# A change to a kernel

A Trainium2 kernel in raw Bass. Each change is traced through the code before it is run; then its result is given, and at the end why.

## The inputs

From the reference program:

~~~python
kernel_name = 'mk_seq_postln_d1_jaxref_r8_995574'
_drawn_inputs = setup_inputs
def setup_inputs(seed: int=0):
    np.random.seed(seed)
    _w = jnp.asarray
    def _L0_attn_setup():
        import jax, jax.numpy as jnp
        import numpy as np
        B, S, DM = (2, 256, 256)
        H, KVH, HD = (16, 4, 128)
        REP = H // KVH
        ROPE_BASE = 10000.0
        EPS = 1e-06
        def _rope_tables(seq_len, dim):
            inv_freq = 1.0 / ROPE_BASE ** (jnp.arange(0, dim, 2, dtype=jnp.float32) / dim)
            t = jnp.arange(seq_len, dtype=jnp.float32)
            freqs = jnp.outer(t, inv_freq)
            emb = jnp.concatenate([freqs, freqs], -1)
            return (jnp.cos(emb), jnp.sin(emb))
        def _rotate_half(x):
            d = x.shape[-1] // 2
            return jnp.concatenate([-x[..., d:], x[..., :d]], axis=-1)
        key = jax.random.key(seed)
        k0, k1, k2, k3, k4 = jax.random.split(key, 5)
        w = lambda k, o, i: jax.random.normal(k, (o, i), jnp.float32) * (1.0 / np.sqrt(i))
        return {'x': jax.random.normal(k0, (B, S, DM), jnp.float32), 'Wq': w(k1, H * HD, DM), 'Wk': w(k2, KVH * HD, DM), 'Wv': w(k3, KVH * HD, DM), 'Wo': w(k4, DM, H * HD)}
    _L0_attn_in = _L0_attn_setup()
    def _L0_ffn_setup():
        import jax, jax.numpy as jnp
        import numpy as np
        D_MODEL = 256
        HIDDEN = int(2 * D_MODEL * 4 / 3)
        def ternary_quant(w):
            s = jnp.mean(jnp.abs(w))
            q = jnp.clip(jnp.round(w / s), -1.0, 1.0) * s
            return w + jax.lax.stop_gradient(q - w)
        key = jax.random.key(seed)
        k0, k1, k2, k3 = jax.random.split(key, 4)
        x = jax.random.normal(k0, (4, 512, D_MODEL), dtype=jnp.float32)
        std_in = 1.0 / np.sqrt(D_MODEL)
        std_h = 1.0 / np.sqrt(HIDDEN)
        w1 = jax.random.uniform(k1, (HIDDEN, D_MODEL), jnp.float32, -std_in, std_in)
        w3 = jax.random.uniform(k2, (HIDDEN, D_MODEL), jnp.float32, -std_in, std_in)
        w2 = jax.random.uniform(k3, (D_MODEL, HIDDEN), jnp.float32, -std_h, std_h)
        return {'x': x, 'w1': w1, 'w3': w3, 'w2': w2}
    _L0_ffn_in = _L0_ffn_setup()
    _d = {'L0_attn_x': _L0_attn_in['x'], 'L0_attn_Wq': _L0_attn_in['Wq'], 'L0_attn_Wk': _L0_attn_in['Wk'], 'L0_attn_Wv': _L0_attn_in['Wv'], 'L0_attn_Wo': _L0_attn_in['Wo'], 'L0_ffn_w1': _L0_ffn_in['w1'], 'L0_ffn_w3': _L0_ffn_in['w3'], 'L0_ffn_w2': _L0_ffn_in['w2']}
    _x0 = _d['L0_attn_x']
    _d['L0_attn_x'] = jax.random.normal(jax.random.fold_in(jax.random.key(seed), 1), (1, 1024, 256), dtype=_x0.dtype)
    del _x0
    return _d
def setup_inputs(seed=0):
    import zlib
    import numpy as np
    out = dict(_drawn_inputs(seed))
    spreads = {}
    factors = {}
    for name, (base, spread) in spreads.items():
        noise = np.random.default_rng([zlib.crc32(name.encode()), seed]).standard_normal(out[name].shape)
        drawn = base * np.exp(spread * noise) if base else spread * noise
        out[name] = jnp.asarray(drawn.astype(out[name].dtype))
    for name, factor in factors.items():
        out[name] = (out[name] * factor).astype(out[name].dtype)
    return out
~~~

## The kernel

This version passes the check below. Parts that the changes do not touch are left out, as marked.

~~~python
from contextlib import ExitStack
import numpy as np
import concourse.bass as bass
from concourse import mybir
P = 128
F32 = mybir.dt.float32
F32R = mybir.dt.float32r
ALU = mybir.AluOpType
ACT = mybir.ActivationFunctionType
S, DM = 1024, 256
HEADS, KV_HEADS, HD = 16, 4, 128
REP = HEADS // KV_HEADS
HIDDEN = int(2 * DM * 4 / 3)
ROPE_BASE = 10000.0
DEN_EPS = 1e-6
LN_EPS = 1e-5
CHUNKS = S // P
KT = DM // P
GROUPS = KV_HEADS
GW = REP * HD
VW = HD + 1
VS = HD + 2
HALF = HD // 2
HALVES = 2
HALF_S = S // HALVES
TILES = HALF_S // P
HC = -(-HIDDEN // P)
HW = HIDDEN // HC + 1
HID = [min(HW, HIDDEN - j * HW) for j in range(HC)]
ROPE_W = HALF + HD
PIECE = KT * GW
LOOP = 4
FFN_LOOP = 12
class Stage:
    def __init__(self, sem, per, whole):
        self.sem, self.step, self.whole = sem, whole // per, whole
    def done(self, base, k=0):
        return base + self.whole + (k + 1) * self.step
def build(nc, x_seq, x_t, wq_t, wk_t, wv_t, wo_t, w1_t, w3_t, w2_t, tables, out):
    with ExitStack() as ctx:
        def sb(name, shape, dt=F32):
            return ctx.enter_context(nc.sbuf_tensor(name, shape, dt))
        def sem(name):
            return ctx.enter_context(nc.semaphore(name))
        def stage(name, per=1, whole=LOOP):
            return Stage(sem(name), per, whole)
# ... lines 47 to 51 left out
        xt_all = sb("xt_all", [P, KT, S])
        raw = sb("raw", [P, 3 * PIECE])
# ... lines 54 to 65 left out
        slots = [raw[:, i * PIECE:(i + 1) * PIECE] for i in range(3)]
# ... lines 67 to 102 left out
        ones = sb("ones", [P, P])
        wsum = sb("wsum", [P, 4])
# ... lines 105 to 115 left out
        ps = ctx.enter_context(nc.psum_tensor("ps", [P, 8, 512], F32))
        proj_ps = [ps[:, 0, :], ps[:, 1, :]]
        turn_ps = ps[:, 2, :]
        score_ps = ps[:, 3, :]
# ... lines 120 to 125 left out
        s_const = sem("first_tables_loaded")
        s_rope = sem("other_tables_loaded")
        s_xt0 = sem("first_xt_loaded")
        s_xt = sem("other_xt_loaded")
        s_x = sem("x_loaded")
        s_w = [sem(f"weight_slot_loaded{i}") for i in range(len(slots))]
        s_ffn = sem("ffn_weights_loaded")
        s_set = sem("buffers_set")
        s_whi = sem("weight_high_split")
        v_wlo = sem("weight_low_split_by_dve")
        g_wlo = sem("weight_low_split_by_pool")
        p_k = stage("k_projected")
        p_v = stage("v_projected")
        p_q = stage("q_projected", GROUPS)
# ... lines 140 to 146 left out
        p_sum = sem("weight_sums_ready")
        a_x = stage("x_high_split")
        a_q = stage("q_exp_relu", GROUPS)
# ... lines 150 to 152 left out
        a_v = stage("v_copied")
        a_at = stage("attn_high_split", GROUPS)
        a_x1 = stage("x1_high_split")
        a_abs = sem("weights_summed")
        v_x = stage("x_low_split")
        v_kr = stage("k_multiplied")
        v_qr = stage("q_multiplied", GROUPS)
        v_kf = stage("kf_ready")
        v_kt = stage("kt_low_split")
        v_qf = stage("qf_ready", GROUPS)
        v_pr = stage("probs_ready", GROUPS)
# ... lines 164 to 174 left out
        v_scale = sem("weight_scales_ready")
# ... lines 176 to 196 left out
        s_out = sem("out_stored")
        C6, C7 = (CHUNKS - 2) * LOOP, (CHUNKS - 1) * LOOP
        H0, H1 = 0, FFN_LOOP
        def start_at_one_round(eng, *stages):
            for st in stages:
                eng.sem_inc(st.sem, st.whole)
        def ends(inst, st):
            inst.then_inc(st.sem, st.step)
        def before(c, g):
            return (c, g - 1) if g else (c - LOOP, GROUPS - 1)
        UNITS = ["k", 0, "v", 1, 2, 3]
        IN_SLOT = [["k", 0], ["v", 1], [2], [3]]
        ROTATED_IN_SLOT = [["k", 0], [1], [2], [3]]
        PRODUCTS = {"k": 0, 0: 1, 1: 0, 2: 1, 3: 0}
        wd = {"k": wk_t, "v": wv_t}
        srcs = []
        for u in UNITS:
            src = wd[u] if u in wd else wq_t[:, u * GW:(u + 1) * GW]
            srcs.append(src.rearrange("(k p) n -> p k n", p=P))
        for g in range(GROUPS):
            srcs.append(wo_t[g * GW:(g + 1) * GW, :].rearrange("(h p) n -> p h n", p=P))
        NW, NU = len(srcs), len(UNITS)
        BY_POOL = [2, 5, 6, 8]
        BY_DVE = [i for i in range(NW) if i not in BY_POOL]
        def raw_piece(i):
            return slots[i % len(slots)].rearrange("p (k n) -> p k n", k=srcs[i].shape[1])
        def split_piece(i):
            if i < NU:
                return w_hi_u[:, i], w_lo_u[:, i]
            g = i - NU
            return wo_hi[:, REP * g:REP * (g + 1), :], wo_lo[:, REP * g:REP * (g + 1), :]
        def wait_low_split(eng, i):
            if i in BY_POOL:
                eng.wait_ge(g_wlo, BY_POOL.index(i) + 1)
            else:
                eng.wait_ge(v_wlo, BY_DVE.index(i) + 1)
        def bank(u):
            return proj_ps[UNITS.index(u) % 2]
        def rows_of(c):
            return bass.ds(c * (P // LOOP), P)
        def r2(half, s):
            b = [kf[0], kf[1], probs, attn][half // FFN_LOOP * 2 + s // 2]
            return b[:, (s % 2) * DM:(s % 2 + 1) * DM]
        block = ctx.enter_context(nc.Block())
        @block.sync
        def _(sp):
            xt_src = x_t.rearrange("(k p) s -> p k s", p=P)
            early = 2 * P + ROPE_W
            def load_piece(i):
                if i >= len(slots):
                    wait_low_split(sp, i - len(slots))
                sp.dma_start(raw_piece(i), srcs[i]).then_inc(s_w[i % len(slots)], 16)
            sp.dma_start(xt_all[:, :, 0:P], xt_src[:, :, 0:P]).then_inc(s_xt0, 16)
            load_piece(0)
            sp.dma_start(const[:, 0:early], tables[:, 0:early]).then_inc(s_const, 16)
            for i in range(1, NU):
                load_piece(i)
            sp.dma_start(xt_all[:, :, P:], xt_src[:, :, P:]).then_inc(s_xt, 16)
            sp.dma_start(const[:, early:], tables[:, early:]).then_inc(s_rope, 16)
            for i in range(NU, NW):
                load_piece(i)
            sp.dma_start(x_all[:, :, :], x_seq.rearrange("(c p) d -> p c d", p=P)).then_inc(s_x, 16)
            for i in range(3, len(slots)):
                wait_low_split(sp, i)
            kn = "p (k n) -> p k n"
            sp.dma_start(raw1.rearrange(kn, k=KT), w1_t.rearrange("(k p) n -> p k n", p=P)).then_inc(s_ffn, 16)
            sp.dma_start(raw3.rearrange(kn, k=KT), w3_t.rearrange("(k p) n -> p k n", p=P)).then_inc(s_ffn, 16)
            full = (HC - 1) * HW
            sp.dma_start(raw2[0:HW, 0:(HC - 1) * DM].rearrange("p (j n) -> p j n", n=DM),
                         w2_t[0:full, :].rearrange("(j p) n -> p j n", p=HW)).then_inc(s_ffn, 16)
            sp.dma_start(raw2[0:HID[-1], (HC - 1) * DM:], w2_t[full:HIDDEN, :]).then_inc(s_ffn, 16)
            for half in (H0, H1):
                for s in range(TILES):
                    sp.wait_ge(f_o.sem, f_o.done(half, s))
                    row = half // FFN_LOOP * TILES + s
                    sp.dma_start(out[row * P:(row + 1) * P, :], x_all[:, row, :]).then_inc(s_out, 16)
            sp.wait_ge(s_out, 16 * CHUNKS)
        @block.tensor
        def _(pe):
            start_at_one_round(pe, p_k, p_v, p_q, p_qt, p_kt, p_sc, p_o, p_at, p_y, p_x1t, f_h, f_y)
            def project(c, u):
                if u == "k":
                    pe.wait_ge(a_x.sem, a_x.done(c))
                    pe.wait_ge(v_x.sem, v_x.done(c))
                    pe.wait_ge(v_qr.sem, v_qr.done(c - LOOP, 2))
                elif u == 0:
                    pe.wait_ge(v_qr.sem, v_qr.done(c, -1))
                elif u == "v":
                    pe.wait_ge(v_kr.sem, v_kr.done(c))
                elif u == 1:
                    pe.wait_ge(v_qr.sem, v_qr.done(c, 0))
                elif u == 2:
                    pe.wait_ge(a_v.sem, a_v.done(c))
                else:
                    pe.wait_ge(v_qr.sem, v_qr.done(c, 1))
                hi, lo = split_piece(UNITS.index(u))
                parts = [(xc_lo, hi), (xc_hi, hi), (xc_hi, lo)]
                for k in range(KT):
                    for n, (xp, wp) in enumerate(parts):
                        last = nc.tensor.matmul(bank(u), xp[:, k, :], wp[:, k, :],
                                                start=(k == 0 and n == 0), stop=(k == KT - 1 and n == 2))
                ends(last, {"k": p_k, "v": p_v}.get(u, p_q))
            def turn_q(c, g):
                pe.wait_ge(g_q.sem, g_q.done(c, g))
                if g == 0:
                    pe.wait_ge(v_kt.sem, v_kt.done(c))
                else:
                    pe.wait_ge(a_q.sem, a_q.done(c, g - 1))
                for h in range(REP):
                    last = nc.tensor.transpose(turn_ps[:, h * P:(h + 1) * P],
                                               q_rot[g][:, h * HD:(h + 1) * HD], ident)
                ends(last, p_qt)
            def turn_k(c, par):
                pe.wait_ge(v_kf.sem, v_kf.done(c))
                pe.wait_ge(a_q.sem, a_q.done(c, -1))
                for g in range(GROUPS):
                    last = nc.tensor.transpose(turn_ps[:, g * P:(g + 1) * P],
                                               kf[par][:, g * HD:(g + 1) * HD], ident)
                ends(last, p_kt)
            def scores(c, g, par):
                pe.wait_ge(a_qh.sem, a_qh.done(c, g))
                pe.wait_ge(g_ql.sem, g_ql.done(c, g))
                pe.wait_ge(a_kt.sem, a_kt.done(c))
                pe.wait_ge(v_kt.sem, v_kt.done(c))
                pe.wait_ge(v_pr.sem, v_pr.done(c, g - 1))
                parts = [(kt_lo, q_hi), (kt_hi, q_hi), (kt_hi, q_lo)]
                for n, (kp, qp) in enumerate(parts):
                    last = nc.tensor.matmul(score_ps, kp[par][:, g * P:(g + 1) * P], qp[:, :],
                                            start=(n == 0), stop=(n == 2))
                ends(last, p_sc)
            def attend(c, g, par, no_state=False, last_chunk=False):
                pe.wait_ge(v_pr.sem, v_pr.done(c, g))
                pe.wait_ge(a_v.sem, a_v.done(c))
                if not last_chunk or g == 0:
                    pe.wait_ge(v_st.sem, v_st.done(c, g - 1))
                pe.wait_ge(v_at.sem, v_at.done(c, g - 1))
                for h in range(REP):
                    o = o_ps[:, h // 2, h % 2, 0:VW]
                    last = nc.tensor.matmul(o, probs[:, h * P:(h + 1) * P], v1[par][:, g, 0:VW],
                                            start=True, stop=no_state)
                    if not no_state:
                        last = nc.tensor.matmul(o, qf[g % 2][:, h * P:(h + 1) * P], state[:, g, 0:VW],
                                                start=False, stop=True)
                if not last_chunk:
                    last = nc.tensor.matmul(upd_ps, kf[par][:, g * HD:(g + 1) * HD],
                                            v1[par][:, g, 0:VW], start=True, stop=True)
                ends(last, p_o)
            def turn_attn(c, g):
                pe.wait_ge(v_at.sem, v_at.done(c, g))
                pe.wait_ge(v_al.sem, v_al.done(c, g - 1))
                if g == 1:
                    pe.wait_ge(v_xl.sem, v_xl.done(c - LOOP))
                for h in range(REP):
                    last = nc.tensor.transpose(at_ps[:, h * P:(h + 1) * P],
                                               attn[:, h * HD:(h + 1) * HD], ident)
                ends(last, p_at)
            def out_project(c, g):
                pe.wait_ge(v_al.sem, v_al.done(c, g))
                if g == 0:
                    pe.wait_ge(v_y.sem, v_y.done(c, -1))
                for h in range(REP):
                    hh = g * REP + h
                    parts = [(at_lo, wo_hi), (at_hi, wo_hi), (at_hi, wo_lo)]
                    for n, (ap, wp) in enumerate(parts):
                        last = nc.tensor.matmul(y_ps, ap[:, h * P:(h + 1) * P], wp[:, hh, :],
                                                start=(hh == 0 and n == 0),
                                                stop=(hh == HEADS - 1 and n == 2))
                if g == GROUPS - 1:
                    ends(last, p_y)
            def turn_x1(c):
                pe.wait_ge(v_x1.sem, v_x1.done(c))
                if c is C7:
                    pe.wait_ge(v_al.sem, v_al.done(c, GROUPS - 1))
                else:
                    pe.wait_ge(v_al.sem, v_al.done(c + LOOP, 0))
                for k in range(KT):
                    last = nc.tensor.transpose(at_ps[:, k * P:(k + 1) * P],
                                               x1c[:, k * P:(k + 1) * P], ident)
                ends(last, p_x1t)
            def hidden(half, j, pair):
                at = half // FFN_LOOP * HALF_S
                n = HID[j]
                for T, dst in zip((T1, T3), h_ps[pair]):
                    for k in range(KT):
                        for m, xp in enumerate([x1t_lo, x1t_hi]):
                            last = nc.tensor.matmul(dst[0:n, :], T[:, k, j * HW:j * HW + n],
                                                    xp[:, k, at:at + HALF_S],
                                                    start=(k == 0 and m == 0), stop=(k == KT - 1 and m == 1))
                ends(last, f_h)
            def down(half, j):
                pe.wait_ge(f_gl.sem, f_gl.done(half, j))
                n = HID[j]
                for s in range(TILES):
                    for m, gp in enumerate([g_lo, g_hi]):
                        last = nc.tensor.matmul(y2_ps[s], gp[0:n, j, s * P:(s + 1) * P], T2[0:n, j, :],
                                                start=(j == 0 and m == 0), stop=(j == HC - 1 and m == 1))
                ends(last, f_y)
            def slot(c, g, par, first=False, x1=True):
                turn_q(c, g + 1) if g < GROUPS - 1 else turn_q(c + LOOP, 0)
                scores(c, g, par)
                if not first:
                    turn_attn(*before(c, g))
                for u in IN_SLOT[g]:
                    project(c + LOOP, u)
                if g == 2:
                    turn_k(c + LOOP, 1 - par)
                attend(c, g, par, no_state=not x1)
                if not first:
                    out_project(*before(c, g))
                if g == 1 and x1:
                    turn_x1(c - LOOP)
            for i, u in enumerate(UNITS):
                wait_low_split(pe, i)
                project(0, u)
            pe.wait_ge(s_const, 16)
            pe.wait_ge(s_set, 1)
            turn_k(0, 0)
            turn_q(0, 0)
            slot(0, 0, 0, first=True, x1=False)
            wait_low_split(pe, NU)
            slot(0, 1, 0, x1=False)
            for i in range(NU + 1, NW):
                wait_low_split(pe, i)
            with pe.Fori(0, (CHUNKS // 2 - 2) * 2 * LOOP + 1, 2 * LOOP) as c:
                slot(c, 2, 0)
                slot(c, 3, 0)
                for g in range(GROUPS):
                    slot(c + LOOP, g, 1)
                slot(c + 2 * LOOP, 0, 0)
                slot(c + 2 * LOOP, 1, 0)
            slot(C6, 2, 0)
            pe.wait_ge(a_abs, 4)
            pe.wait_ge(v_pr.sem, v_pr.done(C6, 2))
            nc.tensor.matmul(score_ps[:, 0:4], ones[:, :], wsum[:, :], start=True, stop=True).then_inc(p_sum, 1)
            pe.wait_ge(v_scale, 2)
            slot(C6, 3, 0)
            for g in range(GROUPS):
                if g < GROUPS - 1:
                    turn_q(C7, g + 1)
                scores(C7, g, 1)
                turn_attn(*before(C7, g))
                if g:
                    pe.wait_ge(f_g.sem, f_g.done(H0, g - 2))
                    hidden(H0, g - 1, 0)
                attend(C7, g, 1, last_chunk=True)
                out_project(*before(C7, g))
                if g == 0:
                    pe.wait_ge(v_t, 2)
                    pe.wait_ge(v_qr.sem, v_qr.done(C7, 3))
                if g == 1:
                    turn_x1(C6)
            pe.wait_ge(f_g.sem, f_g.done(H0, 2))
            hidden(H0, 3, 0)
# ... lines 450 to 454 left out
            hidden(H0, 5, 0)
            pe.wait_ge(a_q.sem, a_q.done(C7, 3))
            pe.wait_ge(v_pr.sem, v_pr.done(C7, 3))
            pe.wait_ge(v_at.sem, v_at.done(C7, 3))
            pe.wait_ge(v_t, 4)
# ... lines 460 to 466 left out
            for j in range(HC):
                if j == 0:
                    pe.wait_ge(f_g.sem, f_g.done(H0, HC - 1))
                elif j == 1:
                    pe.wait_ge(v_y.sem, v_y.done(C7))
                else:
                    pe.wait_ge(f_g.sem, f_g.done(H1, j - 2))
                hidden(H1, j, j % 2)
# ... lines 475 to 480 left out
        @block.scalar
        def _(act):
            start_at_one_round(act, a_x, a_q, a_qh, a_k, a_kt, a_v, a_at, a_x1, f_th, f_gh, f_o)
            def copy(out_ap, in_ap):
                return nc.scalar.activation(out_ap, in_ap, ACT.Copy)
            def split_x(c):
                act.wait_ge(p_q.sem, p_q.done(c, -1))
                ends(copy(xc_hi[:, :, :], xt_all[:, :, rows_of(c)]), a_x)
            def split_weight(i):
                act.wait_ge(s_w[i % len(slots)], 16 * (i // len(slots) + 1))
                copy(split_piece(i)[0], raw_piece(i)).then_inc(s_whi, 1)
            def q_parts(c, g, k_follows=True):
                act.wait_ge(p_qt.sem, p_qt.done(c, g))
                if g == GROUPS - 1 and k_follows:
                    act.wait_ge(v_kf.sem, v_kf.done(c + LOOP))
                else:
                    act.wait_ge(v_qf.sem, v_qf.done(c, g - 1))
                nc.scalar.activation(q_exp[:, :], turn_ps, ACT.Exp)
                ends(nc.scalar.activation(q_relu[:, :], turn_ps, ACT.Relu), a_q)
            def q_high(c, g):
                act.wait_ge(v_qf.sem, v_qf.done(c, g))
                act.wait_ge(p_sc.sem, p_sc.done(c, g - 1))
                ends(copy(q_hi[:, :], qf[g % 2][:, :]), a_qh)
            def k_parts(c):
                act.wait_ge(g_k.sem, g_k.done(c))
                act.wait_ge(v_qf.sem, v_qf.done(c - LOOP, 2))
                nc.scalar.activation(k_exp[:, :], k_rot[:, :], ACT.Exp)
                ends(nc.scalar.activation(k_relu[:, :], k_rot[:, :], ACT.Relu), a_k)
            def copy_v(c, par):
                act.wait_ge(p_v.sem, p_v.done(c))
                act.wait_ge(p_o.sem, p_o.done(c - 2 * LOOP, GROUPS - 1))
                ends(copy(v1[par][:, :, 0:HD], bank("v").rearrange("p (g d) -> p g d", g=GROUPS)), a_v)
            def split_kt(c, par):
                act.wait_ge(p_kt.sem, p_kt.done(c))
                ends(copy(kt_hi[par][:, :], turn_ps), a_kt)
            def split_attn(c, g):
                act.wait_ge(p_at.sem, p_at.done(c, g))
                ends(copy(at_hi[:, :], at_ps), a_at)
            def split_x1(c):
                act.wait_ge(p_x1t.sem, p_x1t.done(c))
                ends(copy(x1t_hi[:, :, rows_of(c)],
                          at_ps[:, 0:DM].rearrange("p (k s) -> p k s", k=KT)), a_x1)
            def slot(c, g, par, first=False, x1=True, further=True):
                nxt = (c, g + 1) if g < GROUPS - 1 else (c + LOOP, 0)
                q_parts(*nxt)
                if not first:
                    split_attn(*before(c, g))
                q_high(*nxt)
                if g == 1:
                    k_parts(c + LOOP)
                    copy_v(c + LOOP, 1 - par)
                    if x1:
                        split_x1(c - LOOP)
                if g == 2:
                    split_kt(c + LOOP, 1 - par)
                if g == 3 and further:
                    split_x(c + 2 * LOOP)
# ... lines 538 to 544 left out
            def split_gate(half, j):
                n = HID[j]
                act.wait_ge(f_g.sem, f_g.done(half, j))
                if half == H1:
                    act.wait_ge(f_y.sem, f_y.done(H0, j))
                ends(copy(g_hi[0:n, j, :], gate[j % 2][0:n, :]), f_gh)
            def normalise(half):
                act.wait_ge(f_nb.sem, f_nb.done(half))
                for s in range(TILES):
                    row = half // FFN_LOOP * TILES + s
                    ends(nc.scalar.activation(x_all[:, row, :], r2(half, s), ACT.Identity,
                                              bias=shift2[:, s:s + 1], scale=rstd2[:, s:s + 1]), f_o)
            act.wait_ge(s_xt0, 16)
            split_x(0)
            for i in range(4):
                split_weight(i)
            k_parts(0)
            split_weight(4)
            act.wait_ge(s_set, 1)
            copy_v(0, 0)
            split_weight(5)
            split_kt(0, 0)
            act.wait_ge(v_kf.sem, v_kf.done(0))
            q_parts(0, 0)
            q_high(0, 0)
            split_weight(6)
            act.wait_ge(s_xt, 16)
            split_x(LOOP)
            slot(0, 0, 0, first=True, x1=False)
            split_weight(7)
            split_weight(8)
            slot(0, 1, 0, x1=False)
            split_weight(9)
            act.wait_ge(s_ffn, 64)
            act.wait_ge(s_set, 2)
            for i in range(7, NW):
                wait_low_split(act, i)
            full = (HC - 1) * DM
            nc.scalar.activation(waste[:, 0:N1], raw1, ACT.Abs, accum_out=wsum[:, 0:1]).then_inc(a_abs, 1)
            act.wait_ge(a_abs, 1)
            nc.scalar.activation(waste[:, 0:N1], raw3, ACT.Abs, accum_out=wsum[:, 1:2]).then_inc(a_abs, 1)
            act.wait_ge(a_abs, 2)
            nc.scalar.activation(waste[0:HW, 0:full], raw2[0:HW, 0:full], ACT.Abs,
                                 accum_out=wsum[0:HW, 2:3]).then_inc(a_abs, 1)
            act.wait_ge(a_abs, 3)
            nc.scalar.activation(waste[0:HID[-1], full:N2], raw2[0:HID[-1], full:N2], ACT.Abs,
                                 accum_out=wsum[0:HID[-1], 3:4]).then_inc(a_abs, 1)
            with act.Fori(0, (CHUNKS // 2 - 2) * 2 * LOOP + 1, 2 * LOOP) as c:
                slot(c, 2, 0)
                slot(c, 3, 0)
                for g in range(GROUPS):
                    slot(c + LOOP, g, 1)
                slot(c + 2 * LOOP, 0, 0)
                slot(c + 2 * LOOP, 1, 0)
            slot(C6, 2, 0)
            slot(C6, 3, 0, further=False)
            for g in range(GROUPS):
                if g < GROUPS - 1:
                    q_parts(C7, g + 1, k_follows=False)
                split_attn(*before(C7, g))
                if g < GROUPS - 1:
                    q_high(C7, g + 1)
                if g == 1:
                    act.wait_ge(g_q.sem, g_q.done(C7, 3))
                    act.wait_ge(v_scale, 3)
                if g:
                    tanh(H0, g - 1, 0)
                if g == 1:
                    split_x1(C6)
                if g:
                    split_gate(H0, g - 1)
# ... lines 616 to 634 left out
        def _(dve):
            start_at_one_round(dve, v_x, v_kr, v_qr, v_kf, v_kt, v_qf, v_pr, v_rden, v_de, v_at, v_st,
                               v_al, v_y, v_bs, v_mv, v_ve, v_x1, v_xl, f_a, f_g, f_gl, f_r, f_bs,
                               f_mv, f_ve, f_nb)
            def split_x(c):
                dve.wait_ge(a_x.sem, a_x.done(c))
                ends(nc.vector.tensor_tensor(xc_lo[:, :, :], xt_all[:, :, rows_of(c)],
                                             xc_hi[:, :, :].bitcast(F32), ALU.subtract), v_x)
            def split_weight(i):
                hi, lo = split_piece(i)
                dve.wait_ge(s_whi, i + 1)
                nc.vector.tensor_tensor(lo, raw_piece(i), hi.bitcast(F32), ALU.subtract).then_inc(v_wlo, 1)
            def rotate(c, u):
                b = PRODUCTS[u]
                if u == "k":
                    dve.wait_ge(p_k.sem, p_k.done(c))
                    dve.wait_ge(g_q.sem, g_q.done(c, -1))
                else:
                    dve.wait_ge(p_q.sem, p_q.done(c, u))
                    if u == 1:
                        dve.wait_ge(g_k.sem, g_k.done(c))
                    else:
                        dve.wait_ge(g_q.sem, g_q.done(c, u - 2))
                cos = rope[:, bass.ds(c * (ROPE_W // LOOP), HALF)]
                sin = rope[:, bass.ds(c * (ROPE_W // LOOP) + HALF, HD)]
                src = bank(u).rearrange("p (a e) -> p a e", e=HALF)
                nc.vector.tensor_tensor(rc[b][:, :].rearrange("p (a e) -> p a e", e=HALF), src,
                                        cos.unsqueeze(1).to_broadcast([P, 2 * REP, HALF]), ALU.mult)
                halves = "p (h t e) -> p h t e"
                sin = sin.rearrange("p (t e) -> p t e", t=2).unsqueeze(1)
                last = nc.vector.tensor_tensor(rs[b][:, :].rearrange(halves, t=2, e=HALF),
                                               bank(u).rearrange(halves, t=2, e=HALF)[:, :, ::-1, :],
                                               sin.to_broadcast([P, REP, 2, HALF]), ALU.mult)
                ends(last, v_kr if u == "k" else v_qr)
            def make_kf(c, par):
                dve.wait_ge(a_k.sem, a_k.done(c))
                dve.wait_ge(p_o.sem, p_o.done(c - 2 * LOOP, GROUPS - 1))
                ends(nc.vector.scalar_tensor_tensor(kf[par][:, :], k_exp[:, :], 1.0, k_relu[:, :],
                                                    ALU.min, ALU.add), v_kf)
            def split_kt(c, par):
                dve.wait_ge(a_kt.sem, a_kt.done(c))
                ends(nc.vector.tensor_tensor(kt_lo[par][:, :], turn_ps, kt_hi[par][:, :].bitcast(F32),
                                             ALU.subtract), v_kt)
            def make_qf(c, g):
                dve.wait_ge(a_q.sem, a_q.done(c, g))
                dve.wait_ge(p_o.sem, p_o.done(c, g - 2))
                ends(nc.vector.scalar_tensor_tensor(qf[g % 2][:, :], q_exp[:, :], 1.0, q_relu[:, :],
                                                    ALU.min, ALU.add), v_qf)
            def mask(c, g):
# ... lines 684 to 686 left out
                ends(nc.vector.tensor_tensor(probs[:, :].rearrange(hq, h=REP),
                                             score_ps.rearrange(hq, h=REP),
                                             causal.unsqueeze(1).to_broadcast([P, REP, P]),
                                             ALU.mult), v_pr)
            def normalise(c, g, last_chunk=False):
                dve.wait_ge(p_o.sem, p_o.done(c, g))
                ends(nc.vector.tensor_scalar(den[:, :].rearrange("p (b h) -> p b h", b=2),
# ... lines 694 to 704 left out
            def split_attn(c, g):
                dve.wait_ge(a_at.sem, a_at.done(c, g))
                ends(nc.vector.tensor_tensor(at_lo[:, :], at_ps, at_hi[:, :].bitcast(F32),
                                             ALU.subtract), v_al)
# ... lines 709 to 725 left out
            def split_x1(c):
                dve.wait_ge(a_x1.sem, a_x1.done(c))
                ends(nc.vector.tensor_tensor(x1t_lo[:, :, rows_of(c)],
                                             at_ps[:, 0:DM].rearrange("p (k s) -> p k s", k=KT),
                                             x1t_hi[:, :, rows_of(c)].bitcast(F32), ALU.subtract), v_xl)
            def slot(c, g, par, first=False, x1=True, further=True):
                mask(c, g)
                if not first:
                    split_attn(*before(c, g))
                if g == 1 and x1:
                    make_x1(c - LOOP)
                make_qf(c, g + 1) if g < GROUPS - 1 else make_qf(c + LOOP, 0)
                if g == 1:
                    make_kf(c + LOOP, 1 - par)
                for u in ROTATED_IN_SLOT[g]:
                    rotate(c + LOOP, u)
                if g == 2:
                    split_kt(c + LOOP, 1 - par)
                normalise(c, g)
                if g == 0 and not first:
                    residual_stats(c - LOOP)
                if g == 1 and x1:
                    split_x1(c - LOOP)
                if g == 3 and further:
                    split_x(c + 2 * LOOP)
# ... lines 751 to 759 left out
            def gate_low(half, j):
                n = HID[j]
                dve.wait_ge(f_gh.sem, f_gh.done(half, j))
                ends(nc.vector.tensor_tensor(g_lo[0:n, j, :], gate[j % 2][0:n, :],
                                             g_hi[0:n, j, :].bitcast(F32), ALU.subtract), f_gl)
# ... lines 765 to 771 left out
            def make_gate(half, j, pair):
                n = HID[j]
                dve.wait_ge(f_a.sem, f_a.done(half, j))
                ends(nc.vector.scalar_tensor_tensor(gate[j % 2][0:n, :], gate_a[0:n, :], scale[0:n, 7:8],
                                                    h_ps[pair][1][0:n, :], ALU.mult, ALU.mult), f_g)
# ... lines 777 to 791 left out
            def shifts(half):
                dve.wait_ge(f_rs.sem, f_rs.done(half))
                ends(nc.vector.scalar_tensor_tensor(shift2[:, :], mv2[:, :, 0], -1.0, rstd2[:, :],
                                                    ALU.mult, ALU.mult), f_nb)
            for par in range(2):
                nc.vector.memset(v1[par][:, :, HD:VS], 1.0)
            nc.vector.memset(state[:, :, :], 0.0)
            nc.vector.memset(ones[:, :], 1.0)
            nc.vector.memset(neg_half[:, :], -0.5).then_inc(s_set, 1)
            nc.vector.memset(wsum[:, :], 0.0).then_inc(s_set, 1)
            dve.wait_ge(s_xt0, 16)
            split_x(0)
            split_weight(0)
            split_weight(1)
            dve.wait_ge(s_const, 16)
            rotate(0, "k")
            rotate(0, 0)
            split_weight(3)
            split_weight(4)
            rotate(0, 1)
            make_kf(0, 0)
            rotate(0, 2)
            split_kt(0, 0)
            make_qf(0, 0)
            rotate(0, 3)
            dve.wait_ge(s_rope, 16)
            dve.wait_ge(s_xt, 16)
            split_x(LOOP)
            slot(0, 0, 0, first=True, x1=False)
            split_weight(7)
            dve.wait_ge(s_x, 16)
            slot(0, 1, 0, x1=False)
            split_weight(9)
            with dve.Fori(0, (CHUNKS // 2 - 2) * 2 * LOOP + 1, 2 * LOOP) as c:
                slot(c, 2, 0)
                slot(c, 3, 0)
                for g in range(GROUPS):
                    slot(c + LOOP, g, 1)
                slot(c + 2 * LOOP, 0, 0)
                slot(c + 2 * LOOP, 1, 0)
            slot(C6, 2, 0)
            inv = 1.0 / (HIDDEN * DM)
            dve.wait_ge(p_sum, 1)
            nc.vector.tensor_scalar(scale[:, 0:3], score_ps[:, 0:3], inv, None, ALU.mult).then_inc(v_scale, 1)
            dve.wait_ge(v_scale, 1)
            nc.vector.scalar_tensor_tensor(scale[:, 2:3], score_ps[:, 3:4], inv, scale[:, 2:3],
                                           ALU.mult, ALU.add).then_inc(v_scale, 1)
            dve.wait_ge(v_scale, 2)
            nc.vector.tensor_scalar(scale[:, 3:6], scale[:, 0:3], 0.5, None, ALU.mult)
            nc.vector.tensor_scalar(scale[:, 8:11], scale[:, 0:3], -0.5, None, ALU.mult)
            nc.vector.tensor_scalar(scale[:, 6:7], scale[:, 0:1], 0.5, None, ALU.mult)
            nc.vector.tensor_scalar(scale[:, 7:8], scale[:, 0:1], scale[:, 1:2], 0.5, ALU.mult,
                                    ALU.mult).then_inc(v_scale, 1)
            slot(C6, 3, 0, further=False)
            dve.wait_ge(v_scale, 3)
            dve.wait_ge(a_abs, 4)
            ternary(0, raw1, w_hi[:, 0:N1], 0)
            full, at2 = (HC - 1) * DM, 2 * N1
            for g in range(GROUPS):
                mask(C7, g)
                split_attn(*before(C7, g))
                if g == 1:
                    make_x1(C6)
                if g < GROUPS - 1:
                    make_qf(C7, g + 1)
                if g:
                    silu_part(H0, g - 1, 0)
                    make_gate(H0, g - 1, 0)
                if g == 0:
                    ternary(1, raw3, w_hi[:, N1:2 * N1], 1)
                normalise(C7, g, last_chunk=True)
                if g == 0:
                    residual_stats(C6)
# ... lines 865 to 904 left out
        def _(pool):
            start_at_one_round(pool, g_k, g_q, g_ql, g_rs, g_x1, f_rs)
            def split_weight(i):
                hi, lo = split_piece(i)
                pool.wait_ge(s_whi, i + 1)
                nc.gpsimd.tensor_tensor(lo, raw_piece(i), hi.bitcast(F32), ALU.subtract).then_inc(g_wlo, 1)
            def add_rotation(c, u):
                b = PRODUCTS[u]
                if u == "k":
                    pool.wait_ge(v_kr.sem, v_kr.done(c))
                    pool.wait_ge(a_k.sem, a_k.done(c, -1))
                    dst, st = k_rot, g_k
                else:
                    pool.wait_ge(v_qr.sem, v_qr.done(c, u))
                    pool.wait_ge(p_qt.sem, p_qt.done(c - LOOP, u))
                    dst, st = q_rot[u], g_q
                ends(nc.gpsimd.tensor_tensor(dst[:, :], rc[b][:, :], rs[b][:, :], ALU.add), st)
            def q_low(c, g):
                pool.wait_ge(a_qh.sem, a_qh.done(c, g))
                ends(nc.gpsimd.tensor_tensor(q_lo[:, :], qf[g % 2][:, :], q_hi[:, :].bitcast(F32),
                                             ALU.subtract), g_ql)
            def power(c):
                pool.wait_ge(v_ve.sem, v_ve.done(c))
                ends(nc.gpsimd.tensor_tensor(rstd[:, :], veps[:, :], neg_half[:, 0:1], ALU.pow), g_rs)
            def keep_x1(c):
                pool.wait_ge(v_x1.sem, v_x1.done(c))
                ends(nc.gpsimd.tensor_copy(x_all[:, bass.ds(c // LOOP, 1), :],
                                           x1c[:, :].rearrange("p (a d) -> p a d", a=1)), g_x1)
            def slot(c, g, first=False, x1=True):
                q_low(c, g + 1) if g < GROUPS - 1 else q_low(c + LOOP, 0)
                for u in ROTATED_IN_SLOT[g]:
                    add_rotation(c + LOOP, u)
                if g == 0 and not first:
                    power(c - LOOP)
                if g == 1 and x1:
                    keep_x1(c - LOOP)
            pool.wait_ge(s_set, 1)
            split_weight(2)
            add_rotation(0, "k")
            add_rotation(0, 0)
            split_weight(5)
            add_rotation(0, 1)
            add_rotation(0, 2)
            q_low(0, 0)
            add_rotation(0, 3)
            split_weight(6)
            slot(0, 0, first=True)
            split_weight(8)
            slot(0, 1, x1=False)
            with pool.Fori(0, (CHUNKS // 2 - 2) * 2 * LOOP + 1, 2 * LOOP) as c:
                slot(c, 2)
                slot(c, 3)
                for g in range(GROUPS):
                    slot(c + LOOP, g)
                slot(c + 2 * LOOP, 0)
                slot(c + 2 * LOOP, 1)
            slot(C6, 2)
            slot(C6, 3)
            q_low(C7, 1)
            power(C6)
            q_low(C7, 2)
            keep_x1(C6)
            q_low(C7, 3)
            power(C7)
            keep_x1(C7)
# ... lines 970 to 983 left out
def kernel(L0_attn_x, L0_attn_Wq, L0_attn_Wk, L0_attn_Wv, L0_attn_Wo, L0_ffn_w1, L0_ffn_w3, L0_ffn_w2):
# ... lines 985 to 996 left out
    args = [nc.dram_tensor(n, a.shape, mybir.dt.from_np(a.dtype), kind="ExternalInput").ap()
            for n, a in arrays.items()]
    out = nc.dram_tensor("out", (S, DM), F32, kind="ExternalOutput").ap()
# ... lines 1000 to 1003 left out
~~~

## The check

Each version is built for the chip and then run in the instruction-level simulator with its race detector on. The run must end, and the outputs must be finite and agree with the reference within bounds. A version can fail by a data race, a semaphore race, a deadlock, NaN or inf, wrong values, a read of memory that it has not written, or a refusal by the build. The simulator fills memory that was never written with NaN and refuses most reads of bytes that still belong to an earlier tile.

## Change 1, to the kernel above

~~~diff
--- before.py
+++ after.py
@@ -200,6 +200,8 @@
         def start_at_one_round(eng, *stages):
             for st in stages:
                 eng.sem_inc(st.sem, st.whole)
+        def skip_first_chunk(eng, *stages):
+            start_at_one_round(eng, *stages)
         def ends(inst, st):
             inst.then_inc(st.sem, st.step)
         def before(c, g):
@@ -216,7 +218,7 @@
         for g in range(GROUPS):
             srcs.append(wo_t[g * GW:(g + 1) * GW, :].rearrange("(h p) n -> p h n", p=P))
         NW, NU = len(srcs), len(UNITS)
-        BY_POOL = [2, 5, 6, 8]
+        BY_POOL = [4, 5, 6, 8]
         BY_DVE = [i for i in range(NW) if i not in BY_POOL]
         def raw_piece(i):
             return slots[i % len(slots)].rearrange("p (k n) -> p k n", k=srcs[i].shape[1])
@@ -296,9 +298,26 @@
                         last = nc.tensor.matmul(bank(u), xp[:, k, :], wp[:, k, :],
                                                 start=(k == 0 and n == 0), stop=(k == KT - 1 and n == 2))
                 ends(last, {"k": p_k, "v": p_v}.get(u, p_q))
-            def turn_q(c, g):
+            def project_first(i):
+                u = UNITS[i]
+                pe.wait_ge(s_w[i], 16)
+                if u == "v":
+                    pe.wait_ge(v_kr.sem, v_kr.done(0))
+                elif u == 1:
+                    pe.wait_ge(v_qr.sem, v_qr.done(0, 0))
+                elif u == 2:
+                    pe.wait_ge(a_v.sem, a_v.done(0))
+                elif u == 3:
+                    pe.wait_ge(v_qr.sem, v_qr.done(0, 1))
+                for k in range(KT):
+                    last = nc.tensor.matmul(bank(u), xt_all[:, k, 0:P], raw_piece(i)[:, k, :],
+                                            start=(k == 0), stop=(k == KT - 1))
+                ends(last, {"k": p_k, "v": p_v}.get(u, p_q))
+            def turn_q(c, g, first=False):
                 pe.wait_ge(g_q.sem, g_q.done(c, g))
-                if g == 0:
+                if first:
+                    pass
+                elif g == 0:
                     pe.wait_ge(v_kt.sem, v_kt.done(c))
                 else:
                     pe.wait_ge(a_q.sem, a_q.done(c, g - 1))
@@ -306,9 +325,9 @@
                     last = nc.tensor.transpose(turn_ps[:, h * P:(h + 1) * P],
                                                q_rot[g][:, h * HD:(h + 1) * HD], ident)
                 ends(last, p_qt)
-            def turn_k(c, par):
+            def turn_k(c, par, first=False):
                 pe.wait_ge(v_kf.sem, v_kf.done(c))
-                pe.wait_ge(a_q.sem, a_q.done(c, -1))
+                pe.wait_ge(a_q.sem, a_q.done(c, 0 if first else -1))
                 for g in range(GROUPS):
                     last = nc.tensor.transpose(turn_ps[:, g * P:(g + 1) * P],
                                                kf[par][:, g * HD:(g + 1) * HD], ident)
@@ -405,30 +424,36 @@
                     out_project(*before(c, g))
                 if g == 1 and x1:
                     turn_x1(c - LOOP)
-            for i, u in enumerate(UNITS):
+            pe.wait_ge(s_xt0, 16)
+            for i in range(NU - 2):
+                project_first(i)
+            pe.wait_ge(s_const, 16)
+            turn_q(0, 0, first=True)
+            project_first(NU - 2)
+            turn_k(0, 0, first=True)
+            project_first(NU - 1)
+            pe.wait_ge(s_set, 1)
+            for i in (0, 1):
                 wait_low_split(pe, i)
-                project(0, u)
-            pe.wait_ge(s_const, 16)
-            pe.wait_ge(s_set, 1)
-            turn_k(0, 0)
-            turn_q(0, 0)
             slot(0, 0, 0, first=True, x1=False)
-            wait_low_split(pe, NU)
+            for i in (2, 3, NU):
+                wait_low_split(pe, i)
             slot(0, 1, 0, x1=False)
-            for i in range(NU + 1, NW):
+            for i in (4, NU + 1):
                 wait_low_split(pe, i)
+            slot(0, 2, 0, x1=False)
+            pe.wait_ge(a_abs, 4)
+            pe.wait_ge(v_pr.sem, v_pr.done(0, 2))
+            nc.tensor.matmul(score_ps[:, 0:4], ones[:, :], wsum[:, :], start=True, stop=True).then_inc(p_sum, 1)
+            for i in (5, NU + 2, NU + 3):
+                wait_low_split(pe, i)
+            pe.wait_ge(v_scale, 2)
             with pe.Fori(0, (CHUNKS // 2 - 2) * 2 * LOOP + 1, 2 * LOOP) as c:
-                slot(c, 2, 0)
                 slot(c, 3, 0)
                 for g in range(GROUPS):
                     slot(c + LOOP, g, 1)
-                slot(c + 2 * LOOP, 0, 0)
-                slot(c + 2 * LOOP, 1, 0)
-            slot(C6, 2, 0)
-            pe.wait_ge(a_abs, 4)
-            pe.wait_ge(v_pr.sem, v_pr.done(C6, 2))
-            nc.tensor.matmul(score_ps[:, 0:4], ones[:, :], wsum[:, :], start=True, stop=True).then_inc(p_sum, 1)
-            pe.wait_ge(v_scale, 2)
+                for g in range(GROUPS - 1):
+                    slot(c + 2 * LOOP, g, 0)
             slot(C6, 3, 0)
             for g in range(GROUPS):
                 if g < GROUPS - 1:
@@ -484,7 +509,8 @@
             def copy(out_ap, in_ap):
                 return nc.scalar.activation(out_ap, in_ap, ACT.Copy)
             def split_x(c):
-                act.wait_ge(p_q.sem, p_q.done(c, -1))
+                if c is not LOOP:
+                    act.wait_ge(p_q.sem, p_q.done(c, -1))
                 ends(copy(xc_hi[:, :, :], xt_all[:, :, rows_of(c)]), a_x)
             def split_weight(i):
                 act.wait_ge(s_w[i % len(slots)], 16 * (i // len(slots) + 1))
@@ -554,30 +580,27 @@
                     row = half // FFN_LOOP * TILES + s
                     ends(nc.scalar.activation(x_all[:, row, :], r2(half, s), ACT.Identity,
                                               bias=shift2[:, s:s + 1], scale=rstd2[:, s:s + 1]), f_o)
-            act.wait_ge(s_xt0, 16)
-            split_x(0)
+            skip_first_chunk(act, a_x)
             for i in range(4):
                 split_weight(i)
             k_parts(0)
-            split_weight(4)
-            act.wait_ge(s_set, 1)
             copy_v(0, 0)
-            split_weight(5)
+            q_parts(0, 0, k_follows=False)
+            q_high(0, 0)
             split_kt(0, 0)
-            act.wait_ge(v_kf.sem, v_kf.done(0))
-            q_parts(0, 0)
-            q_high(0, 0)
-            split_weight(6)
             act.wait_ge(s_xt, 16)
             split_x(LOOP)
+            split_weight(4)
             slot(0, 0, 0, first=True, x1=False)
-            split_weight(7)
-            split_weight(8)
+            for i in (5, 6, 7):
+                split_weight(i)
             slot(0, 1, 0, x1=False)
-            split_weight(9)
+            for i in (8, 9):
+                split_weight(i)
+            slot(0, 2, 0, x1=False)
             act.wait_ge(s_ffn, 64)
             act.wait_ge(s_set, 2)
-            for i in range(7, NW):
+            for i in (7, 8):
                 wait_low_split(act, i)
             full = (HC - 1) * DM
             nc.scalar.activation(waste[:, 0:N1], raw1, ACT.Abs, accum_out=wsum[:, 0:1]).then_inc(a_abs, 1)
@@ -590,13 +613,11 @@
             nc.scalar.activation(waste[0:HID[-1], full:N2], raw2[0:HID[-1], full:N2], ACT.Abs,
                                  accum_out=wsum[0:HID[-1], 3:4]).then_inc(a_abs, 1)
             with act.Fori(0, (CHUNKS // 2 - 2) * 2 * LOOP + 1, 2 * LOOP) as c:
-                slot(c, 2, 0)
                 slot(c, 3, 0)
                 for g in range(GROUPS):
                     slot(c + LOOP, g, 1)
-                slot(c + 2 * LOOP, 0, 0)
-                slot(c + 2 * LOOP, 1, 0)
-            slot(C6, 2, 0)
+                for g in range(GROUPS - 1):
+                    slot(c + 2 * LOOP, g, 0)
             slot(C6, 3, 0, further=False)
             for g in range(GROUPS):
                 if g < GROUPS - 1:
@@ -799,37 +820,29 @@
             nc.vector.memset(ones[:, :], 1.0)
             nc.vector.memset(neg_half[:, :], -0.5).then_inc(s_set, 1)
             nc.vector.memset(wsum[:, :], 0.0).then_inc(s_set, 1)
-            dve.wait_ge(s_xt0, 16)
-            split_x(0)
+            skip_first_chunk(dve, v_x)
             split_weight(0)
-            split_weight(1)
             dve.wait_ge(s_const, 16)
             rotate(0, "k")
+            split_weight(1)
             rotate(0, 0)
-            split_weight(3)
-            split_weight(4)
+            make_kf(0, 0)
             rotate(0, 1)
-            make_kf(0, 0)
+            split_weight(2)
+            make_qf(0, 0)
             rotate(0, 2)
             split_kt(0, 0)
-            make_qf(0, 0)
             rotate(0, 3)
-            dve.wait_ge(s_rope, 16)
             dve.wait_ge(s_xt, 16)
             split_x(LOOP)
+            dve.wait_ge(s_rope, 16)
+            split_weight(3)
             slot(0, 0, 0, first=True, x1=False)
             split_weight(7)
             dve.wait_ge(s_x, 16)
             slot(0, 1, 0, x1=False)
             split_weight(9)
-            with dve.Fori(0, (CHUNKS // 2 - 2) * 2 * LOOP + 1, 2 * LOOP) as c:
-                slot(c, 2, 0)
-                slot(c, 3, 0)
-                for g in range(GROUPS):
-                    slot(c + LOOP, g, 1)
-                slot(c + 2 * LOOP, 0, 0)
-                slot(c + 2 * LOOP, 1, 0)
-            slot(C6, 2, 0)
+            slot(0, 2, 0, x1=False)
             inv = 1.0 / (HIDDEN * DM)
             dve.wait_ge(p_sum, 1)
             nc.vector.tensor_scalar(scale[:, 0:3], score_ps[:, 0:3], inv, None, ALU.mult).then_inc(v_scale, 1)
@@ -842,6 +855,12 @@
             nc.vector.tensor_scalar(scale[:, 6:7], scale[:, 0:1], 0.5, None, ALU.mult)
             nc.vector.tensor_scalar(scale[:, 7:8], scale[:, 0:1], scale[:, 1:2], 0.5, ALU.mult,
                                     ALU.mult).then_inc(v_scale, 1)
+            with dve.Fori(0, (CHUNKS // 2 - 2) * 2 * LOOP + 1, 2 * LOOP) as c:
+                slot(c, 3, 0)
+                for g in range(GROUPS):
+                    slot(c + LOOP, g, 1)
+                for g in range(GROUPS - 1):
+                    slot(c + 2 * LOOP, g, 0)
             slot(C6, 3, 0, further=False)
             dve.wait_ge(v_scale, 3)
             dve.wait_ge(a_abs, 4)
@@ -939,26 +958,24 @@
                 if g == 1 and x1:
                     keep_x1(c - LOOP)
             pool.wait_ge(s_set, 1)
-            split_weight(2)
             add_rotation(0, "k")
             add_rotation(0, 0)
-            split_weight(5)
             add_rotation(0, 1)
+            q_low(0, 0)
             add_rotation(0, 2)
-            q_low(0, 0)
             add_rotation(0, 3)
-            split_weight(6)
             slot(0, 0, first=True)
+            for i in (4, 5, 6):
+                split_weight(i)
+            slot(0, 1, x1=False)
             split_weight(8)
-            slot(0, 1, x1=False)
+            slot(0, 2)
             with pool.Fori(0, (CHUNKS // 2 - 2) * 2 * LOOP + 1, 2 * LOOP) as c:
-                slot(c, 2)
                 slot(c, 3)
                 for g in range(GROUPS):
                     slot(c + LOOP, g)
-                slot(c + 2 * LOOP, 0)
-                slot(c + 2 * LOOP, 1)
-            slot(C6, 2)
+                for g in range(GROUPS - 1):
+                    slot(c + 2 * LOOP, g)
             slot(C6, 3)
             q_low(C7, 1)
             power(C6)
~~~

### Trace

1. The diff, in order:
- `skip_first_chunk` repeats the `sem_inc` of `st.whole`; it is used on `a_x` (ACT) and `v_x` (DVE).
- `BY_POOL` becomes `[4, 5, 6, 8]`, so `BY_DVE` is `[0, 1, 2, 3, 7, 9]`; this touches `g_wlo` and `v_wlo`.
- `project_first` is new: PE reads `xt_all[:, k, 0:P]` and `raw_piece(i)`, writes banks 0 and 1, and waits `s_w[i]`.
- `turn_q` and `turn_k` gain `first`, and their order on `turn_ps` (bank 2) is swapped.
- PE prologue: weight waits are spread over slots, `slot(0, 2)` is peeled, and the `wsum` matmul moves before the loop.
- ACT: `split_x(LOOP)` loses its `p_q` wait. The prologue is reordered, with waits on `s_xt0`, `s_set` 1 and `v_kf.done(0)` removed. The low-split wait is cut to `(7, 8)`.
- DVE and Pool: the prologues are reordered, and the loops start at `slot(c, 3)`.

2. Skipped rounds. `Stage.step` for `a_x` is 4, and `done(0)` is 0+4+4 = 8. Two increments of 4 give 8, so `project` would find chunk 0 done; `split_x(LOOP)` brings 12 = `done(4)`. The same holds for `v_x`. The dropped `p_q` wait guarded `xc_hi` against chunk 0 readers, and chunk 0 now reads `xt_all`, so no earlier reader exists. In loop calls `c` is a loop expression or an integer such as 8, so `is not LOOP` keeps the wait. This closes.

3. Split counts. DVE issues 0, 1, 2, 3, 7, 9, which matches `BY_DVE`; Pool issues 4, 5, 6, 8, which matches `BY_POOL`. PE waits for 0 and 1 before `slot(0,0)` (units "k", 0 of chunk 1), 2, 3, 6 before `slot(0,1)` ("v", 1 and Wo group 0), 4, 7 before `slot(0,2)`, and 5, 8, 9 before the loop. Each use follows its wait.

4. Loop trips. The bound is (4-2)*8+1 = 17, so `c` = 0, 8, 16. A trip runs (c,3), all of c+4, then (c+8, 0..2). The last ends at (24, 2), and `C6` = 24 continues with `slot(C6, 3)`. Every engine's loop agrees.

5. `project_first` operands. `xt_all` and `raw` have the default F32, and the output is an F32 bank of 512 columns. The operands are [128,128] and [128,512], which fits the one-bank limit. Bank reuse: "v" waits `v_kr.done(0)`, 1 waits `v_qr.done(0, 0)`, 2 waits `a_v.done(0)`, 3 waits `v_qr.done(0, 1)`. Each is the reader of the bank's earlier content. `xt_all` columns 0 to 127 are covered by `s_xt0`. This closes.

6. Could the prologue deadlock? PE runs "k", 0, "v" (after DVE's `rotate(0,"k")`) and 1 (after `rotate(0,0)`). Pool adds k, so ACT's `k_parts` proceeds: its `v_qf.done(-4, 2)` is 3, below the start value 4. ACT then copies v, and `turn_q(0,0)` follows Pool's `g_q`. `q_parts(0,0)` needs `v_qf.done(0,-1)` = 4, which the start meets. `turn_k` waits `v_kf` and `a_q.done(0, 0)`; DVE's `make_kf` needs only `a_k`. No cycle appears.

7. The moved `wsum` matmul. ACT's sums come after `slot(0,2)` on ACT, and they need `s_ffn` 64, so pieces 3 to 6 must be split. Pool splits 4, 5, 6 after `slot(0,0)`, and ACT provides the highs. PE waits `a_abs` 4 and `v_pr.done(0, 2)`, then writes `score_ps`. DVE reads it after `p_sum`, and PE waits `v_scale` 2 before the next scores. This closes.

8. Who else touches `raw_piece(i)` once PE reads it? Formerly only ACT, DVE and Pool read raw pieces. SP reloads a slot with `if i >= len(slots): wait_low_split(sp, i - len(slots))`. The slot list is extended in lines left out. `s_w[i]` for i up to 5 needs at least six slots. The baseline's ACT waits on `range(7, NW)` before writing `waste` fit seven slots, with pieces 7, 8, 9 returning to slots 0, 1, 2. With six slots piece 6 would return to slot 0 under the same rule.

9. Is slot 0's reload ordered after PE's read? SP's `load_piece(7)` waits `v_wlo >= 1`. That increment is DVE's `split_weight(0)`, which waits only `s_whi >= 1`. That increment is ACT's `split_weight(0)`, which waits only `s_w[0] >= 16`. DVE issues `split_weight(0)` before `rotate(0, "k")`, the first DVE instruction that waits on `p_k`. SP's other prologue DMAs wait on no PE semaphore. So `project_first(0)` reads slot 0 after `s_w[0]` and `s_xt0`, while the DMA of piece 7 may write it, and no chain joins the two. PE may still be held on `s_xt0`, on which DVE and ACT no longer wait. The Trainium skill's page on DMA says the ordering a kernel has is the completion semaphore; here nothing waits for PE's completion at all.

10. Slot 1: piece 8 waits `v_wlo >= 2`. DVE's `split_weight(1)` follows `rotate(0,"k")` but precedes `rotate(0,0)`, so `p_k` is known and unit 0's completion is not. `project_first(1)` reads slot 1 and is likewise unordered with the reload. Slot 2: `split_weight(2)` follows `rotate(0,1)`, which waits `p_q.done(0, 1)`. PE issued "v" before unit 1, and the Trainium skill's TensorE page has matmuls complete in program order, so slot 2 closes.

11. Later raw reuse. The FFN weights wait for low splits 3 to 6. DVE splits 3 after `rotate(0,3)`, and Pool splits 4 to 6 after `slot(0,0)`, which follows all of PE's first projections through the query chain. Those reads are ordered.

12. Removed `v_kf.done(0)` before `q_parts(0, 0)`. In the steady state `q_parts(c, 3)` waits `v_kf.done(c+LOOP)`, and `k_parts` waits `v_qf`, which suggests that `k_exp` and `q_exp` share bytes. Their declarations are left out. If they do, `q_parts(0,0)` now needs only `p_qt` and `v_qf.done(0,-1)`, neither of which implies `make_kf(0,0)`: a second possible unordered write.

13. Is the semaphore use of `s_w[0]` itself at fault? The threshold 16 can be met only by piece 0, since piece 7 is issued after `v_wlo >= 1`, itself after `s_w[0] >= 16`. Step 9's fault is therefore in memory and not in the wait.

14. Weighing: counts, banks, loop trips and progress hold. The first fault met should be the DMA of a later weight piece into slot 0 (and slot 1) with nothing ordering it after PE's raw-weight matmuls. Timing may make values right in a run, but the race detector is expected to report the pair. The one reservation is the unprinted slot list. The forecast is a data race.

Verdict before the run: it fails with a data race (chance of passing: 10 in 100).

### Result

The version failed with a data race.

~~~text
RaceCondition: Single-core race (core 0)
WRITE(raw) without proper synchronization with prior op READ(raw) which is PE instruction #1, but this WRITE is only synchronized with PE instructions through #0. The current op is SDMA packets on HWDGE queue of SP (qSPDynamicHW) engines 0,1,2,3,4,5,6,7,8,9,10,11,12,13,14,15 (#11 on engine 0).
Prior Instruction I-111 :  PE Matmult wait:S[weight_slot_loaded0]>=16 out=[dt.float32@ps_set:[[4096, 128], [1, 512]]] in=[dt.float32@raw_set:[[3072, 128], [1, 512]], dt.float32@xt_all_set:[[2048, 128], [1, 128]]] start_tensor_calc=True stop_tensor_calc=False tile_size=(128, 128) tile_position=(0, 0) 
Current Instruction I-64 :  SP DMACopy wait:S[weight_low_split_by_dve]>=1 out=[dt.float32@raw_set:[[3072, 128], [256, 4], [1, 256]]] in=[dt.float32@wo_t_set+131072:[[256, 128], [32768, 4], [1, 256]]] queue=qSPDynamicHW mode=Copy oob_is_err=True cce_op=AluOpType.bypass single_packet=False ant_dge_precooked=True  update:S[weight_slot_loaded0]+=16
~~~

## Trying a fix

Steps 9 and 10 found it. I-111 is unit "k"'s first `project_first` matmul, PE #1; I-64 is piece 7's DMA, waiting only `weight_low_split_by_dve` >= 1. Slot 1 has the same slip. Also mended: `turn_q(0, 1)` overwrites `turn_ps` before `split_kt(0, 0)` finishes; step 12's likely overlap.

~~~diff
--- before.py
+++ after.py
@@ -433,4 +433,5 @@
             turn_k(0, 0, first=True)
             project_first(NU - 1)
+            pe.wait_ge(v_kt.sem, v_kt.done(0))
             pe.wait_ge(s_set, 1)
             for i in (0, 1):
@@ -586,4 +587,5 @@
             k_parts(0)
             copy_v(0, 0)
+            act.wait_ge(v_kf.sem, v_kf.done(0))
             q_parts(0, 0, k_follows=False)
             q_high(0, 0)
@@ -822,9 +824,9 @@
             nc.vector.memset(wsum[:, :], 0.0).then_inc(s_set, 1)
             skip_first_chunk(dve, v_x)
-            split_weight(0)
             dve.wait_ge(s_const, 16)
             rotate(0, "k")
+            split_weight(0)
+            rotate(0, 0)
             split_weight(1)
-            rotate(0, 0)
             make_kf(0, 0)
             rotate(0, 1)
~~~

Each low split that frees slot 0 or 1 now follows the rotation that waits for PE's projection, with `v_wlo` counts unchanged. `v_kt` holds PE until both `turn_ps` readers finish; `v_kf` holds `q_parts(0, 0)` until `make_kf(0, 0)`. Neither new wait closes a cycle: `make_kf` needs only `a_k`, and `split_kt` needs units PE already issued. Aliases in left-out buffers, moved by the later splits and earlier sums, remain the main risk. Chance of passing: 80 in 100.

The patched version passed the check.

The run confirms that the patched version passes as a whole, not any hunk alone, nor on a chip. Moving the splits cures slots 0 and 1, giving up their overlap with the first projections. The `v_kt` wait closes a possible overwrite; the `v_kf` wait rests on left-out lines and may over-order. "`make_kf` needs only `a_k`" is false: it also waits `p_o`, at 0, and follows `rotate(0, 0)`.

## Why change 1 failed

A reload must follow every reader of the bytes, on every engine. The rule is the race detector's, and the Trainium skill's architecture page agrees that engines synchronise only through semaphores. Before the change PE read the split copies, and a raw piece's only readers were its high and low splits. The low split waits for the high, so one wait covered both. A chip has no other order here, so a late PE could multiply by the wrong weights (not run).

The trace in hindsight. The forecast was right. Step 9 decided it, with the exact pair. Step 8's inference of seven slots is settled: piece 7 does update `weight_slot_loaded0`.

Step 10's slot 1 race holds by the code (not run alone). Step 6 also says that `make_kf` needs only `a_k`, which is false for the same reasons; neither the `p_o` wait nor the earlier `rotate(0, 0)` makes a cycle. Step 12 rests on left-out declarations. The patched version adds the `v_kf` wait, but its pass does not settle whether the bytes are shared.

Step 14 weighs that "counts, banks, loop trips and progress hold", and for the banks that fails. After `turn_k(0, 0, first=True)`, `turn_q(0, 1)` waits `g_q.done(0, 1)` and `a_q.done(0, 0)`, neither implying that `split_kt` has read bank 2. The old order had `turn_q(0, 0)` wait for `v_kt`. The patched version adds `v_kt.done(0)` before `slot(0, 0, ...)`; no run showed the overwrite.

To carry over. When a change gives a reloaded buffer a reader on another engine, check that the reload's wait follows that reader's completion as well as the old readers'. When two users of one PSUM bank swap order, recheck what each waits for before overwriting it.
